# A change to a kernel

A Trainium2 kernel in raw Bass. Each change is traced through the code before it is run; then its result is given, and at the end why.

## The inputs

From the reference program:

~~~python
kernel_name = 'mk_vit_tower_cls_d1_tok_img512_r4_086c2f'
~~~

The reference program's inputs, by name, type and shape:

~~~text
x: float32 [64, 2, 104, 104]
cls_tok: float32 [1, 1, 128]
L0_tok_gamma: float32 [10, 104, 104]
L0_tok_beta: float32 [10, 104, 104]
L0_tok_W: float32 [128, 10, 8, 8]
L0_tok_b: float32 [128]
L0_attn_Wq: float32 [128, 128]
L0_attn_Wk: float32 [128, 128]
L0_attn_Wv: float32 [128, 128]
L0_attn_memory0: float32 [128, 128]
L0_ffn_W: float32 [7, 160, 160]
L0_ffn_b: float32 [7, 160]
~~~

## The kernel

This version passes the check below. Parts that the changes do not touch are left out, as marked.

~~~python
from contextlib import ExitStack
import concourse.bass as bass
from concourse import mybir
F32 = mybir.dt.float32
F32R = mybir.dt.float32r
ALU = mybir.AluOpType
ACT = mybir.ActivationFunctionType
AX = mybir.AxisListType
P = 128
B = 64
E = 128
S = 104
HALF = 4
N = S // (2 * HALF)
PATCHES = N * N
SHIFTS = 5
LR = 0.01
LN_EPS = 1e-5
TOK_EPS = 1e-7
PIXELS = 2 * SHIFTS * S * S
TILES = (PATCHES + 1) // 2
PER_GROUP = 4
GROUPS = (TILES + PER_GROUP - 1) // PER_GROUP
TOKENS = 2 * PER_GROUP
COLS = TOKENS * B
EARLY = 5
LEAD = 2
START = -LEAD * PER_GROUP
CONV_END = 71
ROW_SLOTS = 4
ROW = (N + N + 1) * B
RING = 2 * N
G_SLOTS = 10
VALUE_SLOTS = 8
STATE_SLOTS = 8
H_SLOTS = 5
H2_SLOTS = 6
OUT_SLOTS = 6
PRODUCTS = 3
TERM_ROWS = PRODUCTS * TOKENS * 2
STAT_CHUNKS = [(0, 16), (16, 16), (32, 20), (52, 16), (68, 16), (84, 12), (96, 8)]
STATS = [(0, 4, "mid", 3), (100, 4, "mid", 3), (0, 4, "edge", 2), (100, 4, "edge", 2),
         (4, 48, "edge", 3), (52, 44, "edge", 3), (96, 4, "edge", 3)] + [(4 * q, 4, "mid", 5) for q in range(1, 25)]
WQ, WK, WV, MEM, IDENT, SAME = range(6)
def tokens_of(g):
    return range(TOKENS * g, min(TOKENS * g + TOKENS, PATCHES))
def tiles_of(g):
    return range(PER_GROUP * g, min(PER_GROUP * g + PER_GROUP, TILES))
TOP, BOTTOM = 3, 1
LAST_ROW = N * (N - 1)
# ... lines 51 to 64 left out
def conv_items(g):
    return [(g, s, a, n) for s in range(SHIFTS) for a, n in pieces(g, s)]
LATE_ITEMS = [item for g in range(EARLY, GROUPS) for item in conv_items(g)]
LATE_COST = [n for _, _, _, n in LATE_ITEMS]
FIRST = (2, 2, 1, 1, 1, 1, 1, 1)
def late_item_step(i):
    if i < sum(FIRST):
        return START + next(k for k in range(len(FIRST)) if i < sum(FIRST[:k + 1]))
    return int(sum(LATE_COST[sum(FIRST):i]) / sum(LATE_COST[sum(FIRST):]) * CONV_END)
ITEM_STEPS = [late_item_step(i) for i in range(len(LATE_ITEMS))]
GROUP_STEP = {g: max(st for (gi, _, _, _), st in zip(LATE_ITEMS, ITEM_STEPS) if gi == g) for g in range(EARLY, GROUPS)}
def last_group_of_row(r):
    return (N * r + N - 1) // TOKENS
TAIL = PER_GROUP * (GROUPS - 4)
BACK = 4
def sum_step(t):
    return t - t % PER_GROUP + 1 + t % PER_GROUP // 2
def add_step(g):
    return PER_GROUP * g + 2 * PER_GROUP - 1
def affine_step(g):
    return add_step(g) + 1 + PER_GROUP
def finish_step(t):
    return affine_step(t // PER_GROUP) + 1 + t % PER_GROUP
LAST = GROUPS - 2
LAST_TILES = range(PER_GROUP * LAST, TILES)
EARLY_ROWS = 4
BY_SCALAR = ((2, 4), (3, 4), (4, 3), (4, 4))
ROW_4_TOKENS = {-7: (3, 0, 5), -6: (3, 5, 4), -4: (3, 9, 4), -3: (4, 0, 4), -2: (4, 4, 4), -1: (4, 8, 5)}
EARLY_TOKENS = TOKENS * EARLY
CORNER = 3 * N
def pool_scales(r, s):
    return SHIFTS * (r - 1) + s + 1 - len([at for at in BY_SCALAR if at <= (r, s)])
FIRST_SCALES = (-7, -5, -4, -3, -2)
def scale_step(r, s):
    if r == EARLY_ROWS:
        return FIRST_SCALES[s]
    g = last_group_of_row(r - 2)
    steps = [st for (gi, si, _, _), st in zip(LATE_ITEMS, ITEM_STEPS) if gi == g and si == s]
    return 1 + max(steps)
LATE_SCALES = [(r, s, scale_step(r, s)) for r in range(EARLY_ROWS, N) for s in range(SHIFTS)
               if (r, s) not in BY_SCALAR + ((N - 1, BOTTOM + 1),)]
def tower(nc, x_rows, x_windows, first_offsets, first_gamma, gamma, beta, weight, top_weight, last_row, smalls, bias, owners, cls_tok,
          out, parked):
    with ExitStack() as ctx:
        def sb(name, shape, dtype=F32):
            return ctx.enter_context(nc.sbuf_tensor(name, shape, dtype))
        def pb(name):
            return ctx.enter_context(nc.psum_tensor(name, [P, 512], F32))
        def sem(name):
            return ctx.enter_context(nc.semaphore(name))
# ... lines 115 to 164 left out
        last_var = sb("last_var", [P, PER_GROUP + 1])
# ... lines 166 to 175 left out
        conv_ps = [pb("conv0"), pb("conv1")]
        turn_ps = pb("turn")
        vr_ps = pb("vr_ps")
        first_ps = pb("first_ps")
        out_ps = pb("outs")
        dve_ps = pb("dve")
        second_ps = pb("second_ps")
# ... lines 183 to 241 left out
        g_ready = sem("g_ready")
# ... lines 243 to 253 left out
        vr_ready = sem("vr_ready")
        cls_state_done = sem("cls_state_done")
        first_done = sem("first_done")
        second_done = sem("second_done")
        state_ready = sem("state_ready")
        out_done = sem("out_done")
        h2_ready = sem("h2_ready")
        ln2_stats_ready = sem("ln2_stats_ready")
        ln2_mv_ready = sem("ln2_mv_ready")
# ... lines 263 to 266 left out
        last_three_ready = sem("last_three_ready")
        out_scaled = sem("out_scaled")
        pool_h2_ready = sem("pool_h2_ready")
        last_stored = sem("last_stored")
        def tile_no(t):
            return t + 2
        def states_to(t):
            return 1 + 2 * (t + 1)
        def gain_of(t):
            return ln2_gain[:, ln2_col(t):ln2_col(t) + 1]
        def shift_of(t):
            return ln2_shift[:, ln2_col(t):ln2_col(t) + 1]
        def out_bank(g):
            return {LAST - 1: turn_ps, LAST: conv_ps[0], LAST + 1: vr_ps}.get(g, out_ps)
        def turn_bank(g):
            return turn_ps if g <= LAST else conv_ps[0]
        def vr_bank(t):
            if t in (1, 3):
                return second_ps
            return conv_ps[1] if t >= TAIL + PER_GROUP and t % 2 == 0 else vr_ps
        def rho_of(t):
            return last_rstd[:, t - LAST_TILES[0]:t - LAST_TILES[0] + 1] if t in LAST_TILES else rstd[
                :, t // PER_GROUP, t % PER_GROUP:t % PER_GROUP + 1]
        def high_of(g):
            return last_high[:] if g > LAST else g_high[:, g % 2, 0:len(tiles_of(g)) * E]
        def low_of(g):
            return last_low[:] if g > LAST else g_low[:, g % 2, 0:len(tiles_of(g)) * E]
        def ln2_tiles(g):
            return LAST_TILES if g == LAST else tiles_of(g)
        def ln2_part(buf, g):
            return buf[:, g + BACK, PER_GROUP:PER_GROUP + len(ln2_tiles(g)) + (g == 0)]
        def banks_of(t):
            g = t // PER_GROUP
            if g == LAST - 1:
                return turn_ps, conv_ps[0]
            return (conv_ps[1], None) if g > LAST else (first_ps, second_ps)
        def ln2_col(t):
            return t if t < PER_GROUP else t + 1
        def ln2_cols(g):
            return ln2_col(ln2_tiles(g)[0]), ln2_col(ln2_tiles(g)[-1]) + (2 if g == 0 else 1)
        def last_cols(part):
            return (ln2_col(LAST_TILES[0]), ln2_col(LAST_TILES[3])) if part == 0 else (ln2_col(LAST_TILES[3]), ln2_col(TILES - 1) + 1)
        def last_part(buf, part):
            at = PER_GROUP + 3 * part
            return buf[:, LAST + BACK, at:at + 3 - part]
        def wait_scaled(eng, s, a, n):
            last = (a + n - 1) // N
            if a // N == 0:
                eng.wait_ge(scaled_first, s + 1)
            if a + n - 1 == CORNER:
                eng.wait_ge(corner_scaled, s + 1)
                last -= 1
            if (last, s) in BY_SCALAR:
                eng.wait_ge(scaled_by_scalar, BY_SCALAR.index((last, s)) + 1)
            elif last > 0:
                eng.wait_ge(scaled_rows, pool_scales(last, s))
        def wait_group(eng, g):
            if g < EARLY:
                eng.wait_ge(g_whole, g + 1)
            else:
                eng.wait_ge(g_ready, g + 1)
        def tile_of(buf, slots, t):
            at = (t % PER_GROUP) * E
            return buf[t // PER_GROUP % slots][:, at:at + E]
        def scale_shift(eng, r, s):
            offsets = (r if s < 3 else r - 1) % ROW_SLOTS
            right = N + (s - 1) % 2
            window = rows[:, r % ROW_SLOTS, 0:N] if s == 0 else rows[:, offsets, right:right + N]
            skip = 1 if r * N == CORNER else 0
            gains = gam_first[:, s] if r == 0 else gam[:, s, r * N + skip:r * N + N]
            if (r, s) == (N - 1, BOTTOM):
                gains = bottom[:, E:E + N]
            at = r % 2 * N
            return eng.tensor_tensor(scaled[:, s, at + skip:at + N], window[:, skip:N],
                                     gains.unsqueeze(2).to_broadcast([P, N - skip, B]), ALU.mult)
# ... lines 342 to 344 left out
            def load_row(r):
                if r >= ROW_SLOTS:
                    sp.wait_ge(scaled_rows, pool_scales(r - 3, SHIFTS - 1))
                    sp.wait_ge(scaled_by_scalar, len([at for at in BY_SCALAR if at[0] <= r - 3]))
                    if r - 3 >= CORNER // N:
                        sp.wait_ge(corner_scaled, SHIFTS)
                sp.dma_start(rows[:, r % ROW_SLOTS], x_windows[:, r]).then_inc(row_in[r % ROW_SLOTS], 16)
            def load_images(i):
                row, count = STAT_CHUNKS[i]
                sp.dma_start(images[:, row:row + count], x_rows[:, row:row + count]).then_inc(images_in[i], 16)
            def store(g):
                sp.wait_ge(result_ready, g + 1)
                count = len(tiles_of(g))
                block_of = result[g % OUT_SLOTS].rearrange("p (k e) -> p k e", e=E)
                for half in range(2):
                    sp.dma_start(out[:, bass.ds(1 + TOKENS * g + half, count, 2)],
                                 block_of[half * B:half * B + B, 0:count]).then_inc(stored[g % OUT_SLOTS], 16)
# ... lines 362 to 415 left out
        def _(pe):
            def conv(item):
                g, s, a, n = item
                if s == 0 and a == tokens_of(g)[0] and g >= 2:
                    pe.wait_ge(g_ready, g - 1)
                wait_scaled(pe, s, a, n)
                at, first = (a - tokens_of(g)[0]) * B, s == 0 and a == tokens_of(g)[0]
# ... lines 423 to 438 left out
            def conv_shifts(g, a, z):
                for item in conv_items(g):
                    if a <= item[1] < z:
                        conv(item)
            def late_conv(t, half):
                share = [i for i, st in enumerate(ITEM_STEPS) if st == t]
                mid = (len(share) + 1) // 2
                for i in share[:mid] if half == 0 else share[mid:]:
                    conv(LATE_ITEMS[i])
            def early(g):
                if g > 0:
                    pe.wait_ge(g_whole, g)
                    pe.wait_ge(h_ready, g)
                pe.matmul(turn_ps[:, 0:COLS], terms[:, g], own_scales[:], start=True, stop=True).then_inc(early_terms, 1)
            def turn(g):
                wait_group(pe, g)
                if 0 < g <= LAST:
                    pe.wait_ge(h_ready, g)
                for i in range(len(tiles_of(g))):
                    last = pe.transpose(turn_bank(g)[:, i * E:i * E + E], g_t[:, g % G_SLOTS, i * E:i * E + E],
                                        small[:, IDENT])
                last.then_inc(turned, 1)
            def vr(t):
                g, at = t // PER_GROUP, (t % PER_GROUP) * E
                pe.wait_ge(low_ready, g + 1)
                pe.wait_ge(vr_ready, tile_no(t) - (2 if t >= TAIL + PER_GROUP or 0 < t < PER_GROUP else 1))
                for i, (x, w) in enumerate(((low_of(g), w_high), (high_of(g), w_low), (high_of(g), w_high))):
                    last = pe.matmul(vr_bank(t)[:, 0:2 * E], x[:, at:at + E], w[:], start=(i == 0), stop=(i == 2))
                last.then_inc(vr_done, 1)
            def products(g):
                tiles = tiles_of(g)
                pe.wait_ge(vr_ready, tile_no(tiles[-1]))
                for t in tiles:
                    at, slot = (t % PER_GROUP) * E, t % VALUE_SLOTS
                    first_bank, second_bank = banks_of(t)
                    first = pe.matmul(first_bank[:, at:at + E], values[0:B, slot, 0], values[0:B, slot, 1], start=True,
                                      stop=True, skip_group_check=True)
                    if t < TILES - 1:
                        second = pe.matmul(second_bank[:, at:at + E], values[B:P, slot, 0], values[B:P, slot, 1], start=True,
                                           stop=True, skip_group_check=True)
                first.then_inc(first_done, len(tiles))
                if tiles[-1] < TILES - 1:
                    second.then_inc(second_done, len(tiles))
            def reads(g):
                tiles = tiles_of(g)
                for t in tiles:
                    at = (t % PER_GROUP) * E
                    pe.wait_ge(state_ready, min(states_to(t), states_to(TILES - 1) - 1))
                    for half in range(2 if t < TILES - 1 else 1):
                        a = half * B
                        last = pe.matmul(out_bank(g)[a:a + B, at:at + E], g_t[:, g % G_SLOTS, at + a:at + a + B],
                                         state[:, t % STATE_SLOTS, half], start=True, stop=True, skip_group_check=True)
                last.then_inc(out_done, len(tiles))
            def step(t):
                g, i = t // PER_GROUP, t % PER_GROUP
                if t == START:
                    late_conv(t, 0)
                if i == 0 and g + LEAD < GROUPS:
                    turn(g + LEAD)
                if t > START:
                    late_conv(t, 0)
                if t + PER_GROUP >= 0:
                    vr(t + PER_GROUP)
                if t == TAIL - 1:
                    turn(LAST)
                if i == 1 and g + LEAD + 1 < EARLY:
                    early(g + LEAD + 1)
                late_conv(t, 1)
                if i == 0 and g >= 0:
                    if g > 0:
                        pe.wait_ge(state_ready, states_to(t - 1))
                    products(g)
                    if g > 0:
                        pe.wait_ge(h2_ready, tile_no(t - PER_GROUP - 1))
                        reads(g - 1)
            def tail():
                g = TAIL // PER_GROUP
                pe.wait_ge(state_ready, states_to(TAIL - 1))
                products(g)
                turn(LAST + 1)
                vr(TAIL + 4)
                vr(TAIL + 5)
                pe.wait_ge(h2_ready, tile_no(TAIL - PER_GROUP - 1))
                reads(g - 1)
                vr(TAIL + 6)
                vr(TAIL + 7)
                pe.wait_ge(h_ready, GROUPS)
                products(g + 1)
                vr(TAIL + 8)
                vr(TAIL + 9)
                pe.wait_ge(out_scaled, PER_GROUP)
                reads(g)
                vr(TAIL + 10)
                vr(TAIL + 11)
                pe.wait_ge(state_ready, states_to(TAIL + 3))
                products(LAST)
                vr(TAIL + 12)
                products(LAST + 1)
                pe.wait_ge(state_ready, states_to(TAIL + 7))
                reads(g + 1)
                reads(LAST)
                reads(LAST + 1)
            pe.wait_ge(weight_in, 16)
            conv_shifts(0, 0, SHIFTS)
            pe.wait_ge(small_in, 16)
            pe.wait_ge(gamma_in, 16)
            pe.wait_ge(beta_in, 16)
            pe.wait_ge(ones_ready, 1)
            pe.wait_ge(owners_in, 32)
            for blk, ps in enumerate((turn_ps, second_ps)):
                count = P if blk == 0 else PATCHES - P
                for kind, table in enumerate((bet, gam)):
                    for s in range(SHIFTS):
# ... lines 552 to 558 left out
            pe.wait_ge(centered, 3)
            pe.matmul(out_ps[:, 0:E], wk_c[:], wq_c[:], start=True, stop=True, skip_group_check=True)
            pe.matmul(out_ps[:, E:2 * E], center[:], small[:, WV], start=True, stop=True,
                      skip_group_check=True).then_inc(products_done, 1)
            pe.matmul(first_ps[:, 0:E], wq_c[:], small[:, MEM], start=True, stop=False, skip_group_check=True)
            conv_shifts(1, 0, SHIFTS)
            pe.wait_ge(cls_t_ready, 1)
            pe.wait_ge(w_vr_ready, 2)
            pe.matmul(vr_ps[:, 0:2 * E], cls_t[:], w_vr[:], start=True, stop=True).then_inc(vr_done, 1)
            pe.wait_ge(table_low_ready, 2)
            pe.wait_ge(picks_ready, 2)
# ... lines 570 to 595 left out
            conv_shifts(EARLY - 1, 4, SHIFTS)
            pe.wait_ge(state_ready, 1)
            pe.matmul(out_ps[:, 0:E], cls_t[:], state[:, STATE_SLOTS - 1, 1], start=True,
                      stop=True).then_inc(out_done, 1)
# ... lines 600 to 603 left out
        def _(act):
            def group_out(g):
                cols = len(tokens_of(g)) * B
                if g < EARLY:
                    act.wait_ge(conv_step, SHIFTS * (g + 1))
                else:
                    act.wait_ge(group_done, g - EARLY + 1)
                if g >= G_SLOTS:
                    act.wait_ge(out_done, tile_no(tiles_of(g - G_SLOTS)[-1]))
                act.copy(g_t[:, g % G_SLOTS, 0:cols], conv_ps[g % 2][:, 0:cols]).then_inc(g_ready, 1)
            def scale_token(t, s):
                r, j = t // N, t % N
                window = rows[:, r % ROW_SLOTS, j] if s == 0 else rows[
                    :, (r if s < 3 else r - 1) % ROW_SLOTS, N + (s - 1) % 2 + j]
                return act.activation(scaled[:, s, t % RING], window, ACT.Identity, scale=gam[:, s, t:t + 1])
            def scale_here(r, s):
                for j in range(1 if r * N == CORNER else 0, N):
                    last = scale_part(r, s, j)
                last.then_inc(scaled_by_scalar, 1)
            def scale_part(r, s, j):
                act.wait_ge(row_in[r % ROW_SLOTS], 16 * (r // ROW_SLOTS + 1))
                act.wait_ge(gamma_in, 16)
                act.wait_ge(conv_step, SHIFTS * last_group_of_row(r - 2) + s + 1)
                return scale_token(r * N + j, s)
            def high(g):
                wait_group(act, g)
                if 2 <= g <= LAST:
                    act.wait_ge(vr_done, tile_no(tiles_of(g - 2)[-1]))
                act.copy(high_of(g), g_t[:, g % G_SLOTS, 0:len(tiles_of(g)) * E]).then_inc(high_ready, 1)
            def rows_out(g):
                act.wait_ge(turned, g + 1)
                if g >= H_SLOTS:
                    act.wait_ge(h2_ready, tile_no(tiles_of(g - H_SLOTS)[-1]))
                cols = len(tiles_of(g)) * E
                act.activation(h[g % H_SLOTS][:, 0:cols], turn_bank(g)[:, 0:cols], ACT.Identity,
                               scale=moments[:, 4:5]).then_inc(h_ready, 1)
            def values_out(t):
                act.wait_ge(vr_done, tile_no(t))
                act.wait_ge(rho_ready, min(t // PER_GROUP, LAST) + 2)
                act.activation(values[:, t % VALUE_SLOTS].rearrange("p a e -> p (a e)"), vr_bank(t)[:, 0:2 * E], ACT.Identity,
                               scale=rho_of(t)).then_inc(vr_ready, 1)
            def finish(t):
                g = t // PER_GROUP
                act.wait_ge(ln2_affine_ready, LAST + 2 if t in LAST_TILES[3:] else min(g, LAST) + 1)
                if t == tiles_of(g)[0] and g >= OUT_SLOTS:
                    act.wait_ge(stored[g % OUT_SLOTS], 32 * (g // OUT_SLOTS))
                return act.activation(tile_of(result, OUT_SLOTS, t), tile_of(h2, H2_SLOTS, t), ACT.Identity,
                                      scale=gain_of(t), bias=shift_of(t))
            def finish_next(t):
                last = finish(t)
                if t % PER_GROUP == PER_GROUP - 1:
                    last.then_inc(result_ready, 1)
            def out_copy(t):
                g, at = t // PER_GROUP, (t % PER_GROUP) * E
                act.wait_ge(out_done, tile_no(tiles_of(g)[-1]))
                act.activation(tile_of(h2, H2_SLOTS, t), out_bank(g)[:, at:at + E], ACT.Identity,
                               scale=rho_of(t)).then_inc(out_scaled, 1)
            def finish_cls():
                act.wait_ge(ln2_affine_ready, 1)
                act.activation(cls_result[:], cls_h2[:], ACT.Identity, scale=ln2_gain[:, PER_GROUP:PER_GROUP + 1],
                               bias=ln2_shift[:, PER_GROUP:PER_GROUP + 1])
            def step(t):
                g, i = t // PER_GROUP, t % PER_GROUP
                if i == 0 and g + LEAD < GROUPS:
                    high(g + LEAD)
                if t < 0 and i == 0:
                    rows_out(g + LEAD)
                if t + PER_GROUP >= 0:
                    values_out(t + PER_GROUP)
                if t >= 0 and i == 0 and g + LEAD < GROUPS:
                    rows_out(g + LEAD)
                if t in ROW_4_TOKENS:
                    s, first, count = ROW_4_TOKENS[t]
# ... lines 677 to 680 left out
                if t == finish_step(0):
                    finish_cls()
                for k in range(TILES):
                    if finish_step(k) == t < TAIL - 2:
                        finish_next(k)
                for done, st in GROUP_STEP.items():
                    if st == t:
                        group_out(done)
            def tail():
                rows_out(LAST)
                values_out(TAIL + 4)
                high(LAST)
                values_out(TAIL + 5)
                rows_out(LAST + 1)
                values_out(TAIL + 6)
                values_out(TAIL + 7)
                for t in range(TAIL - PER_GROUP, TAIL):
                    out_copy(t)
                high(LAST + 1)
                for t in range(TAIL - 15, TAIL - 12):
                    finish_next(t)
                for t in LAST_TILES[0:4]:
                    values_out(t)
                for t in range(TAIL, TAIL + 4):
                    out_copy(t)
                values_out(LAST_TILES[4])
                for t in range(TAIL - 12, TAIL - 8):
                    finish_next(t)
                for t in range(TAIL - 8, TAIL - 6):
                    finish_next(t)
                for t in range(TAIL + 4, TAIL + 8):
                    out_copy(t)
                for t in range(TAIL - 6, LAST_TILES[0]):
                    finish_next(t)
                act.wait_ge(stored[LAST % OUT_SLOTS], 32 * (LAST // OUT_SLOTS))
                finish(LAST_TILES[0])
                finish(LAST_TILES[1])
                finish(LAST_TILES[4]).then_inc(result_ready, 2)
                act.wait_ge(result_ready, LAST + 2)
                act.wait_ge(last_three_ready, 1)
                act.dma_start(out[:, bass.ds(2 + TOKENS * LAST, PER_GROUP, 2)],
                              result[LAST % OUT_SLOTS].rearrange("p (k e) -> p k e", e=E)[B:P]).then_inc(last_stored, 16)
            act.dma_start(cls_col[:], cls_tok.rearrange("(e o) -> e o", o=1)).then_inc(cls_in, 16)
            act.dma_start(cls_h[B:P], cls_tok.partition_broadcast(B)).then_inc(cls_in, 16)
            act.wait_ge(owners_zero, 1)
            act.dma_start(own[0:TERM_ROWS], owners).then_inc(owners_in, 16)
            act.dma_start(bias_row[0:1], bias.unsqueeze(0)).then_inc(owners_in, 16)
            act.wait_ge(zeros_ready, 1)
            act.copy(terms[:], zeros[:].unsqueeze(1).to_broadcast([P, GROUPS, E])).then_inc(terms_zero, 1)
            act.wait_ge(cls_in, 32)
            act.wait_ge(cls_padded, 1)
# ... lines 732 to 739 left out
            group_out(0)
            for blk, ps in enumerate((turn_ps, second_ps)):
                count = P if blk == 0 else PATCHES - P
                act.wait_ge(tables_done, blk + 1)
                act.copy(term_parts[0:count, blk, :, 0],
                         ps[0:count, 0:2 * E].rearrange("p (k e) -> p k e", e=E)).then_inc(table_high_ready, 1)
            act.wait_ge(products_done, 1)
            act.copy(w_vr[:, 0:E], out_ps[:, 0:E]).then_inc(w_vr_ready, 1)
            act.mul(w_vr[:, E:2 * E], out_ps[:, E:2 * E], LR).then_inc(w_vr_ready, 1)
            act.wait_ge(w_vr_ready, 2)
            act.copy(w_high[:], w_vr[:]).then_inc(w_high_ready, 1)
# ... lines 751 to 760 left out
            act.copy(terms[0:TERM_ROWS, 0:PER_GROUP], turn_ps[0:TERM_ROWS].rearrange("p (g e) -> p g e", e=E))
            act.copy(terms[0:TERM_ROWS, PER_GROUP], second_ps[0:TERM_ROWS, 0:E]).then_inc(early_rows_ready, 1)
            scale_here(2, 4)
            group_out(2)
            act.wait_ge(cls_state_done, 1)
            act.copy(state[:, STATE_SLOTS - 1, 1], first_ps[:, 0:E]).then_inc(state_ready, 1)
            act.wait_ge(row_in[CORNER // N], 16)
            for s in range(SHIFTS):
# ... lines 769 to 780 left out
        def _(dve):
            def whole(g):
                dve.wait_ge(early_terms, g + 1)
                dve.wait_ge(g_ready, g + 1)
                dve.tensor_tensor(g_t[:, g % G_SLOTS], turn_ps[:, 0:COLS], g_t[:, g % G_SLOTS],
                                  ALU.add).then_inc(g_whole, 1)
            def ln1_stats_of(t):
                g = t // PER_GROUP
                dve.wait_ge(h_ready, g + 1)
                op = dve.bn_stats(ln1_stats[:, t + 1], tile_of(h, H_SLOTS, t))
                if t == tiles_of(g)[-1]:
                    op.then_inc(ln1_stats_ready, 1)
            def first_state(t):
                dve.wait_ge(first_done, t + 1)
                if t >= STATE_SLOTS:
                    dve.wait_ge(out_done, tile_no(t - STATE_SLOTS))
                dve.wait_ge(state_ready, states_to(t - 1))
                at = (t % PER_GROUP) * E
                dve.tensor_tensor(state[:, t % STATE_SLOTS, 0], banks_of(t)[0][:, at:at + E], state[:, (t - 1) % STATE_SLOTS, 1],
                                  ALU.add).then_inc(state_ready, 1)
            def second_state(t):
                dve.wait_ge(second_done, t + 1)
                dve.wait_ge(state_ready, states_to(t) - 1)
                at = (t % PER_GROUP) * E
                dve.tensor_tensor(state[:, t % STATE_SLOTS, 1], banks_of(t)[1][:, at:at + E], state[:, t % STATE_SLOTS, 0],
                                  ALU.add).then_inc(state_ready, 1)
            def ln1_moments(tiles):
                dve.wait_ge(ln1_stats_ready, tiles[-1] // PER_GROUP + 2)
                for t in tiles:
                    last = dve.bn_aggr(ln1_mv[:, t + 1], ln1_stats[:, t + 1])
                last.then_inc(ln1_mv_ready, 1)
            def ln1_variance(tiles, to):
                a, z = tiles[0] + 1, tiles[-1] + 2
                dve.wait_ge(ln1_mv_ready, min(tiles[0] // PER_GROUP, LAST) + 2)
                dve.tensor_scalar(to, ln1_mv[:, a:z, 1], powers[:, 10:11], moments[:, 3:4], ALU.add,
                                  ALU.mult).then_inc(ln1_var_ready, 1)
            def add_out(t):
                g, at, a = t // PER_GROUP, (t % PER_GROUP) * E, P if t < TILES - 1 else B
                bank = out_bank(g)
                dve.wait_ge(out_done, tile_no(tiles_of(g)[-1]))
                if t % PER_GROUP == 0 and g >= H2_SLOTS:
                    dve.wait_ge(result_ready, g - H2_SLOTS + 1)
                dve.scalar_tensor_tensor(tile_of(h2, H2_SLOTS, t)[0:a], bank[0:a, at:at + E], rho_of(t)[0:a],
                                         tile_of(h, H_SLOTS, t)[0:a], ALU.mult, ALU.add).then_inc(h2_ready, 1)
            def ln2_stats_of(t):
                if TAIL - PER_GROUP <= t < LAST_TILES[0]:
                    dve.wait_ge(pool_h2_ready, t // PER_GROUP - TAIL // PER_GROUP + 2)
                else:
                    dve.wait_ge(h2_ready, tile_no(t if t < TAIL else t - 3 * PER_GROUP))
                dve.bn_stats(ln2_stats[:, ln2_col(t)], tile_of(h2, H2_SLOTS, t)).then_inc(ln2_stats_ready, 1)
            def finish_here(t):
                return dve.tensor_scalar(tile_of(result, OUT_SLOTS, t), tile_of(h2, H2_SLOTS, t), gain_of(t), shift_of(t),
                                         ALU.mult, ALU.add)
            def add_cls():
                dve.wait_ge(out_done, 1)
                dve.scalar_tensor_tensor(cls_h2[B:P], out_ps[B:P, 0:E], cls_rho[B:P], cls_h[B:P], ALU.mult,
                                         ALU.add).then_inc(h2_ready, 1)
            def cls_stats():
                dve.wait_ge(h2_ready, 1)
                dve.bn_stats(ln2_stats[:, PER_GROUP], cls_h2[:]).then_inc(ln2_stats_ready, 1)
            def group_stats(g):
                for t in tiles_of(g):
                    ln2_stats_of(t)
            def ln2_moments(g, part=0):
                a, z = ln2_cols(g) if g < LAST else last_cols(part)
                dve.wait_ge(ln2_stats_ready, z)
                for c in range(a, z):
                    last = dve.bn_aggr(ln2_mv[:, c], ln2_stats[:, c])
                last.then_inc(ln2_mv_ready, 1)
            def ln2_variance(g, part=0):
                a, z = ln2_cols(g) if g < LAST else last_cols(part)
                dve.wait_ge(ln2_mv_ready, g + 1 + part)
                to = ln2_part(var, g) if g < LAST else last_part(var, part)
                dve.tensor_scalar(to, ln2_mv[:, a:z, 1], LN_EPS, None, ALU.add).then_inc(ln2_var_ready, 1)
            def ln2_affine(g, part=0):
                a, z = ln2_cols(g) if g < LAST else last_cols(part)
                roots = ln2_part(rstd, g) if g < LAST else last_part(rstd, part)
                if g < LAST - BACK:
                    dve.wait_ge(rho_ready, g + BACK + 2)
                else:
                    dve.wait_ge(ln2_rstd_ready, g - (LAST - BACK) + 1 + part)
                dve.scalar_tensor_tensor(ln2_gain[:, a:z], unit[:, 0:z - a], 1.0, roots, ALU.mult, ALU.add)
                dve.scalar_tensor_tensor(ln2_shift[:, a:z], ln2_mv[:, a:z, 0], -1.0, roots, ALU.mult,
                                         ALU.mult).then_inc(ln2_affine_ready, 1)
            def step(t):
# ... lines 866 to 881 left out
                if t == -2:
                    cls_stats()
                for k in range(GROUPS):
                    if add_step(k) == t - 1:
                        group_stats(k)
                for k in range(GROUPS):
                    if add_step(k) == t:
                        for m in tiles_of(k):
                            add_out(m)
                for k in range(GROUPS):
                    if add_step(k) == t - 1:
                        ln2_moments(k)
                        ln2_variance(k)
                if i == 2 and ahead < GROUPS:
                    ln1_moments(tiles_of(ahead))
                    ln1_variance(tiles_of(ahead), var[:, ahead, 0:PER_GROUP])
                if i == 2 and ahead + 1 < EARLY:
                    whole(ahead + 1)
                for k in range(GROUPS):
                    if affine_step(k) == t:
                        ln2_affine(k)
            def tail():
                g = TAIL // PER_GROUP
                group_stats(g - 2)
                ln2_moments(g - 2)
                ln2_variance(g - 2)
                ln2_affine(g - 3)
                first_state(TAIL)
                ln1_stats_of(LAST_TILES[0])
                second_state(TAIL)
                ln1_stats_of(LAST_TILES[1])
                first_state(TAIL + 1)
                ln1_stats_of(LAST_TILES[2])
                second_state(TAIL + 1)
                ln1_stats_of(LAST_TILES[3])
                first_state(TAIL + 2)
                ln1_stats_of(LAST_TILES[4])
                second_state(TAIL + 2)
                ln1_moments(LAST_TILES)
                first_state(TAIL + 3)
                ln1_variance(LAST_TILES, last_var[:])
                second_state(TAIL + 3)
                ln2_affine(g - 2)
                first_state(TAIL + 4)
                second_state(TAIL + 4)
                first_state(TAIL + 5)
                second_state(TAIL + 5)
                ln2_stats_of(TAIL - 4)
                first_state(TAIL + 6)
                ln2_stats_of(TAIL - 3)
                second_state(TAIL + 6)
                ln2_stats_of(TAIL - 2)
                first_state(TAIL + 7)
                ln2_stats_of(TAIL - 1)
                second_state(TAIL + 7)
                ln2_moments(g - 1)
                ln2_variance(g - 1)
                first_state(LAST_TILES[0])
                second_state(LAST_TILES[0])
                ln2_stats_of(TAIL)
                first_state(LAST_TILES[1])
                ln2_stats_of(TAIL + 1)
                second_state(LAST_TILES[1])
                ln2_stats_of(TAIL + 2)
                first_state(LAST_TILES[2])
                ln2_stats_of(TAIL + 3)
                second_state(LAST_TILES[2])
                ln2_affine(g - 1)
                first_state(LAST_TILES[3])
                ln2_moments(g)
                second_state(LAST_TILES[3])
                ln2_variance(g)
                first_state(LAST_TILES[4])
                group_stats(g + 1)
                ln2_moments(g + 1)
                ln2_variance(g + 1)
                for t in LAST_TILES[0:3]:
                    add_out(t)
                for t in LAST_TILES[0:3]:
                    ln2_stats_of(t)
                ln2_moments(LAST, 0)
                ln2_variance(LAST, 0)
                for t in LAST_TILES[3:]:
                    add_out(t)
                for t in LAST_TILES[3:]:
                    ln2_stats_of(t)
                ln2_moments(LAST, 1)
                ln2_variance(LAST, 1)
                ln2_affine(g)
                ln2_affine(g + 1)
                ln2_affine(LAST, 0)
                dve.wait_ge(ln2_affine_ready, LAST + 1)
                dve.wait_ge(stored[LAST % OUT_SLOTS], 32 * (LAST // OUT_SLOTS))
                finish_here(LAST_TILES[2])
                ln2_affine(LAST, 1)
                dve.wait_ge(ln2_affine_ready, LAST + 2)
                finish_here(LAST_TILES[3]).then_inc(last_three_ready, 1)
            dve.memset(zeros[:], 0.0).then_inc(zeros_ready, 1)
            dve.memset(cls_t[:], 0.0).then_inc(cls_padded, 1)
            dve.memset(cls_h[0:B], 0.0)
            dve.memset(cls_h2[0:B], 0.0)
            dve.memset(scale_cols[:], 0.0).then_inc(scale_cols_zero, 1)
# ... lines 984 to 1007 left out
            dve.wait_ge(weight_means_ready, 2)
            dve.tensor_scalar(w_minus[:], w_mv[:, :, 0], -1.0, None, ALU.mult).then_inc(weight_means_ready, 1)
            dve.wait_ge(cls_in, 32)
            dve.bn_stats(ln1_stats[:, 0], cls_h[:]).then_inc(ln1_stats_ready, 1)
            dve.wait_ge(ln1_stats_ready, 1)
            dve.bn_aggr(ln1_mv[:, 0], ln1_stats[:, 0]).then_inc(ln1_mv_ready, 1)
            dve.wait_ge(ln1_mv_ready, 1)
            dve.tensor_scalar(cls_var[:], ln1_mv[:, 0, 1:2], LN_EPS, None, ALU.add).then_inc(ln1_var_ready, 1)
            dve.wait_ge(picks_ready, 1)
            for kind in range(2):
# ... lines 1018 to 1055 left out
            dve.wait_ge(image_sums_done, 1)
            dve.tensor_scalar(moments[:, 0:1], both[:, 0:1], 1.0 / PIXELS ** 2, None, ALU.mult).then_inc(stats_step, 1)
            dve.tensor_scalar(moments[:, 6:7], both[:, 0:1], -1.0 / PIXELS, None, ALU.mult).then_inc(stats_step, 1)
            dve.wait_ge(stats_step, 5)
            dve.tensor_scalar(moments[:, 2:3], both[:, 0:1], moments[:, 0:1], TOK_EPS, ALU.mult,
# ... lines 1061 to 1080 left out
        def _(pool):
            def scale(r, s):
                if s == 0:
                    pool.wait_ge(row_in[r % ROW_SLOTS], 16 * (r // ROW_SLOTS + 1))
                if r >= 2:
                    pool.wait_ge(conv_step, SHIFTS * last_group_of_row(r - 2) + s + 1)
                if (r, s) == (N - 1, BOTTOM):
                    pool.wait_ge(bottom_in, 16)
                scale_shift(pool, r, s).then_inc(scaled_rows, 2 if (r, s) == (N - 1, BOTTOM) else 1)
            def low(g):
                pool.wait_ge(high_ready, g + 1)
                pool.tensor_tensor(low_of(g), g_t[:, g % G_SLOTS, 0:len(tiles_of(g)) * E], high_of(g),
                                   ALU.subtract).then_inc(low_ready, 1)
            def power(g):
                back, cols = g - BACK, PER_GROUP
                pool.wait_ge(ln1_var_ready, g + 2)
                if back >= 0:
                    pool.wait_ge(ln2_var_ready, back + 1)
                    cols = 2 * PER_GROUP + (back == 0)
                pool.tensor_tensor(rstd[:, g, 0:cols], var[:, g, 0:cols], powers[:, 0:cols], ALU.pow).then_inc(rho_ready, 1)
            def add_outs(g):
                pool.wait_ge(out_scaled, tiles_of(g)[-1] - TAIL + PER_GROUP + 1)
                pool.tensor_tensor(h2[g % H2_SLOTS], h2[g % H2_SLOTS], h[g % H_SLOTS], ALU.add).then_inc(pool_h2_ready, 1)
            def ln2_power(g):
                pool.wait_ge(ln2_var_ready, g + 1)
                pool.tensor_tensor(ln2_part(rstd, g), ln2_part(var, g), powers[:, 0:PER_GROUP],
                                   ALU.pow).then_inc(ln2_rstd_ready, 1)
            def last_power(part):
                pool.wait_ge(ln2_var_ready, LAST + 1 + part)
                pool.tensor_tensor(last_part(rstd, part), last_part(var, part), powers[:, 0:3 - part],
                                   ALU.pow).then_inc(ln2_rstd_ready, 1)
            def step(t):
                g, i = t // PER_GROUP, t % PER_GROUP
                if i == 0 and g + LEAD < GROUPS:
                    low(g + LEAD)
                if i == 3 and g + LEAD < GROUPS:
                    power(g + LEAD)
                for r, s, st in LATE_SCALES:
                    if st == t:
                        scale(r, s)
            def tail():
                ln2_power(LAST - 4)
                low(LAST)
                pool.wait_ge(ln1_var_ready, LAST + 2)
                pool.tensor_tensor(last_rstd[:], last_var[:], powers[:, 0:PER_GROUP + 1], ALU.pow).then_inc(rho_ready, 1)
                low(LAST + 1)
                add_outs(TAIL // PER_GROUP - 1)
                ln2_power(LAST - 3)
                add_outs(TAIL // PER_GROUP)
                ln2_power(LAST - 2)
                add_outs(TAIL // PER_GROUP + 1)
                ln2_power(LAST - 1)
                last_power(0)
                last_power(1)
            pool.memset(powers[:, 0:9], -0.5)
            pool.memset(powers[:, 9:10], 0.5).then_inc(consts_ready, 1)
            for a, z in ((0, 2), (2, 4), (4, 5), (5, 6), (6, 7), (7, len(STATS))):
                _, n_rows, cols, w = STATS[a]
                count = n_rows * (S - 2 * HALF if cols == "mid" else 2 * HALF)
                pool.memset(stat_w[:, 0, 2 * a:2 * z], float(w * count // 2))
                last = pool.memset(stat_w[:, 1, 2 * a:2 * z], float(w))
            last.then_inc(consts_ready, 1)
            pool.wait_ge(gamma_in, 16)
            for r in range(1, EARLY_ROWS):
                for s in range(SHIFTS):
                    if r == 2 and s == 0:
                        pool.wait_ge(consts_ready, 2)
                        pool.wait_ge(ln1_var_ready, 1)
                        pool.tensor_tensor(cls_rho[:], cls_var[:], powers[:, 0:1], ALU.pow).then_inc(rho_ready, 1)
                    if r == EARLY_ROWS - 1 and s == 1:
                        pool.wait_ge(image_var_ready, 1)
                        pool.tensor_tensor(moments[:, 4:6], moments[:, 3:4].to_broadcast([P, 2]), powers[:, 8:10],
                                           ALU.pow).then_inc(image_power_ready, 1)
                    if (r, s) not in BY_SCALAR:
# ... lines 1155 to 1158 left out
def kernel(x, cls_tok, L0_tok_gamma, L0_tok_beta, L0_tok_W, L0_tok_b, L0_attn_Wq, L0_attn_Wk, L0_attn_Wv,
# ... lines 1160 to 1163 left out
    def windows(a):
        m = a.shape[0]
        a = a.reshape(m, 2, N, 2, HALF, N, 2, HALF)
        return a.transpose(3, 6, 1, 4, 7, 0, 2, 5).reshape(P, m, N, N)
# ... lines 1168 to 1189 left out
    arrays = {
# ... lines 1191 to 1201 left out
        "owners": np.tile(np.repeat(np.eye(TOKENS, dtype=np.float32), 2, axis=0), (PRODUCTS, 1)),
# ... lines 1203 to 1206 left out
    for name, a in arrays.items():
        in_map[name] = np.ascontiguousarray(a)
        args.append(nc.dram_tensor(name, in_map[name].shape, F32, kind="ExternalInput").ap())
    args.append(nc.dram_tensor("out", (B, PATCHES + 1, E), F32, kind="ExternalOutput").ap())
    args.append(nc.dram_tensor("parked", (PATCHES, 2, 2, E), F32, kind="Internal").ap())
# ... lines 1212 to 1214 left out
~~~

## The check

Each version is built for the chip and then run in the instruction-level simulator with its race detector on. The run must end, and the outputs must be finite and agree with the reference within bounds. A version can fail by a data race, a semaphore race, a deadlock, NaN or inf, wrong values, a read of memory that it has not written, or a refusal by the build. The simulator fills memory that was never written with NaN and refuses most reads of bytes that still belong to an earlier tile. The race detector takes semaphore waits and drains, with what follows from them, as order. Queue order serves between TensorE's matmuls and transposes, except in the row-tile case below; on another engine it does not order a compute instruction's write after an earlier compute instruction's read, whatever the distance. It also counts as data races, when nothing orders them, two engines on one PSUM bank and 32-partition quadrant, reads included; two matmuls from different row tiles of one tiling mode into one bank and quadrant; and two Pool instructions in which different Q7 cores both read or both write the same 16 partitions, the cores being counted from each operand's start partition. A wait on an engine's compute instruction covers its earlier compute instructions. Most reads of SBUF or PSUM bytes last written under another tensor's name are refused, padding included.

## Change 1, to the kernel above

~~~diff
--- before.py
+++ after.py
@@ -513,15 +513,15 @@
                         reads(g - 1)
             def tail():
                 g = TAIL // PER_GROUP
+                vr(TAIL + 4)
                 pe.wait_ge(state_ready, states_to(TAIL - 1))
                 products(g)
                 turn(LAST + 1)
-                vr(TAIL + 4)
                 vr(TAIL + 5)
+                vr(TAIL + 6)
+                vr(TAIL + 7)
                 pe.wait_ge(h2_ready, tile_no(TAIL - PER_GROUP - 1))
                 reads(g - 1)
-                vr(TAIL + 6)
-                vr(TAIL + 7)
                 pe.wait_ge(h_ready, GROUPS)
                 products(g + 1)
                 vr(TAIL + 8)
@@ -533,9 +533,9 @@
                 pe.wait_ge(state_ready, states_to(TAIL + 3))
                 products(LAST)
                 vr(TAIL + 12)
-                products(LAST + 1)
                 pe.wait_ge(state_ready, states_to(TAIL + 7))
                 reads(g + 1)
+                products(LAST + 1)
                 reads(LAST)
                 reads(LAST + 1)
             pe.wait_ge(weight_in, 16)
@@ -690,15 +690,15 @@
                 rows_out(LAST)
                 values_out(TAIL + 4)
                 high(LAST)
+                rows_out(LAST + 1)
                 values_out(TAIL + 5)
-                rows_out(LAST + 1)
                 values_out(TAIL + 6)
                 values_out(TAIL + 7)
+                for t in range(TAIL - 15, TAIL - 12):
+                    finish_next(t)
                 for t in range(TAIL - PER_GROUP, TAIL):
                     out_copy(t)
                 high(LAST + 1)
-                for t in range(TAIL - 15, TAIL - 12):
-                    finish_next(t)
                 for t in LAST_TILES[0:4]:
                     values_out(t)
                 for t in range(TAIL, TAIL + 4):
@@ -706,11 +706,9 @@
                 values_out(LAST_TILES[4])
                 for t in range(TAIL - 12, TAIL - 8):
                     finish_next(t)
-                for t in range(TAIL - 8, TAIL - 6):
-                    finish_next(t)
                 for t in range(TAIL + 4, TAIL + 8):
                     out_copy(t)
-                for t in range(TAIL - 6, LAST_TILES[0]):
+                for t in range(TAIL - 8, LAST_TILES[0]):
                     finish_next(t)
                 act.wait_ge(stored[LAST % OUT_SLOTS], 32 * (LAST // OUT_SLOTS))
                 finish(LAST_TILES[0])
@@ -926,49 +924,49 @@
                 second_state(TAIL + 4)
                 first_state(TAIL + 5)
                 second_state(TAIL + 5)
+                first_state(TAIL + 6)
                 ln2_stats_of(TAIL - 4)
-                first_state(TAIL + 6)
+                second_state(TAIL + 6)
                 ln2_stats_of(TAIL - 3)
-                second_state(TAIL + 6)
+                first_state(TAIL + 7)
                 ln2_stats_of(TAIL - 2)
-                first_state(TAIL + 7)
+                second_state(TAIL + 7)
                 ln2_stats_of(TAIL - 1)
-                second_state(TAIL + 7)
+                first_state(LAST_TILES[0])
                 ln2_moments(g - 1)
+                second_state(LAST_TILES[0])
                 ln2_variance(g - 1)
-                first_state(LAST_TILES[0])
-                second_state(LAST_TILES[0])
+                first_state(LAST_TILES[1])
                 ln2_stats_of(TAIL)
-                first_state(LAST_TILES[1])
+                second_state(LAST_TILES[1])
                 ln2_stats_of(TAIL + 1)
-                second_state(LAST_TILES[1])
+                first_state(LAST_TILES[2])
                 ln2_stats_of(TAIL + 2)
-                first_state(LAST_TILES[2])
+                second_state(LAST_TILES[2])
                 ln2_stats_of(TAIL + 3)
-                second_state(LAST_TILES[2])
-                ln2_affine(g - 1)
                 first_state(LAST_TILES[3])
                 ln2_moments(g)
                 second_state(LAST_TILES[3])
                 ln2_variance(g)
                 first_state(LAST_TILES[4])
+                ln2_affine(g - 1)
                 group_stats(g + 1)
                 ln2_moments(g + 1)
                 ln2_variance(g + 1)
                 for t in LAST_TILES[0:3]:
                     add_out(t)
+                ln2_affine(g)
                 for t in LAST_TILES[0:3]:
                     ln2_stats_of(t)
                 ln2_moments(LAST, 0)
                 ln2_variance(LAST, 0)
                 for t in LAST_TILES[3:]:
                     add_out(t)
+                ln2_affine(g + 1)
                 for t in LAST_TILES[3:]:
                     ln2_stats_of(t)
                 ln2_moments(LAST, 1)
                 ln2_variance(LAST, 1)
-                ln2_affine(g)
-                ln2_affine(g + 1)
                 ln2_affine(LAST, 0)
                 dve.wait_ge(ln2_affine_ready, LAST + 1)
                 dve.wait_ge(stored[LAST % OUT_SLOTS], 32 * (LAST // OUT_SLOTS))
@@ -1125,10 +1123,10 @@
                 pool.tensor_tensor(last_rstd[:], last_var[:], powers[:, 0:PER_GROUP + 1], ALU.pow).then_inc(rho_ready, 1)
                 low(LAST + 1)
                 add_outs(TAIL // PER_GROUP - 1)
+                add_outs(TAIL // PER_GROUP)
                 ln2_power(LAST - 3)
-                add_outs(TAIL // PER_GROUP)
+                add_outs(TAIL // PER_GROUP + 1)
                 ln2_power(LAST - 2)
-                add_outs(TAIL // PER_GROUP + 1)
                 ln2_power(LAST - 1)
                 last_power(0)
                 last_power(1)
~~~

### Trace

1. Hunks in diff order.
 - PE tail: `vr(TAIL + 4)` goes ahead of the state wait, `products(g)` and `turn(LAST + 1)`; `vr(TAIL + 6)`, `vr(TAIL + 7)` go ahead of `reads(g - 1)`. Banks conv1, vr_ps, out_ps; semaphores low_ready, vr_ready, vr_done.
 - PE tail: `products(LAST + 1)` moves after `reads(g + 1)`. Banks conv1, turn_ps.
 - ACT tail: `rows_out(LAST + 1)` before `values_out(TAIL + 5)`; three `finish_next` before the `out_copy` loop; two `finish_next` after a later one.
 - DVE tail: `ln2_stats_of` and `ln2_moments(g - 1)` slide by one state, `ln2_variance(g - 1)` by two; `ln2_affine(g - 1)`, `(g)`, `(g + 1)` move.
 - Pool tail: `add_outs` ahead of `ln2_power`.

2. Constants. N = 13, PATCHES = 169, TILES = 85, GROUPS = 22, TAIL = 72, LAST = 20, g = 18. Group 21 has one token and one tile, 84. Bank of vr(76): `return conv_ps[1] if t >= TAIL + PER_GROUP and t % 2 == 0 else vr_ps`, so conv1.

3. Who used conv1 last before vr(76)? Group 21's convolution is odd, and `act.copy(g_t[:, g % G_SLOTS, 0:cols], conv_ps[g % 2][:, 0:cols]).then_inc(g_ready, 1)` reads conv1 in `group_out(21)`. In the old order vr(76) followed `turn(LAST + 1)`, whose `wait_group(eng, 21)` is `eng.wait_ge(g_ready, 22)`: that covered the read. The new order puts vr(76) before it. Does another wait cover it?

4. When does ACT issue group_out(21)? The body of `pieces` is left out, but the last item has one token, and `late_item_step` gives int((T-1)/T * 71). For any T of at least 71 this is 70. Late tokens times shifts are 129 * 5 = 645 at full coverage, less the first ten items of at most 8 tokens, so T is in the hundreds. GROUP_STEP[21] = 70. In ACT's `step(70)`, `values_out(t + PER_GROUP)` is values_out(74), and the `group_out(done)` loop is at the end, after it.

5. vr(76)'s waits. `pe.wait_ge(low_ready, g + 1)` is 20, given by Pool's low(19) at step 68, which rests on high(19) of ACT step 68. `pe.wait_ge(vr_ready, tile_no(t) - (2 ...))` is 78 - 2 = 76, and values_out(74) brings vr_ready to 76. That covers ACT only through values_out(74), which precedes group_out(21).

6. PE waits just before. In PE `step(70)` the last conv items of group 21 are issued. In `step(71)`, vr(75) waits vr_ready 77 - 1 = 76, again values_out(74). `turn(LAST)` waits g_ready 21 (group 20) and h_ready 20, rows_out(19) at ACT step 68. i = 3, so no products or reads. vr(76) then comes next. No wait reaches g_ready 22 or any ACT instruction after group_out(21); values_out(75) is not awaited.

7. Consequence. group_out(21) can start only after the conv matmuls end, then copies conv1[:, 0:64]; vr(76) writes conv1[:, 0:256] with only vr(75) and turn(20) between. TensorE program order orders vr(76) after the convolution, not after ACT's read. The Trainium skill's PSUM page states that a TensorE write and a ScalarE read on one bank and quadrant at once collide, and that hardware does not arbitrate. The pair is unordered by semaphores, a data race on the same bytes as well.

8. vr(77..79). vr(78) waits values_out(76), vr(79) waits values_out(77); ACT issues both before its out_copy loop, and neither needs reads(17). rows_out(21) waits turned 22, from turn(21), which does not need values_out(77). No cycle.

9. products(21) later: it writes conv1 after vr_ready 86, so after values_out(84). ACT reaches values_out(84) before out_copy(76), so reads(19) does not block it. first_state(84) waits out_done 78, given by reads(19), which PE issues first. Closed.

10. DVE and Pool. ln2_affine(17) waits ln2_rstd_ready 2, after add_outs(18), which wants out_scaled 8: out_copy(72..75), ahead of any finish needing affine(17). add_outs(19) wants 12: out_copy(76..79), preceded by finish of tiles 60..63, needing only ln2_affine_ready 16 from ln2_affine(15). ln2_affine(18) then waits 3, supplied after add_outs(19). add_out(80) wants result_ready 15, tile 59, finished earlier. No deadlock appears.

11. Weighing: one fault stands, conv1 written by vr(76) with group_out(21)'s read unordered, because the g_ready 22 wait now comes after it. The detector judges by semaphore order, so it is met whatever the timing. The forecast is a data race.

Verdict before the run: it fails with a data race (chance of passing: 5 in 100).

### Result

The version failed with a data race.

~~~text
PsumBankConflict: PSUM bank conflict (core 0): PE WRITE(conv1) and the earlier Activation READ(conv1) both use PSUM bank 1, partitions 0-31, and nothing orders them: the earlier instruction is Activation instruction #272 and engine PE is only synchronized with Activation instructions through #271.
Prior Instruction I-2601 : ACT TensorCopy wait:S[out_done]>=49 out=[dt.float32@g_t_set+512:[[5120, 128], [1, 64]]] in=[dt.float32@conv1_set:[[512, 128], [1, 64]]]  update:S[g_ready]++1
Current Instruction I-1696 :  PE Matmult wait:S[vr_ready]>=76 out=[dt.float32@conv1_set:[[512, 128], [1, 256]]] in=[dt.float32r@w_high_set:[[256, 128], [1, 256]], dt.float32r@g_low_set+512:[[1024, 128], [1, 128]]] start_tensor_calc=True stop_tensor_calc=False tile_size=(128, 128) tile_position=(0, 0) 
~~~

## Trying a fix

Steps 3 and 7 already found this fault: I-1696 is the first matmul of `vr(TAIL + 4)`, and I-2601, Activation #272, is `group_out(21)` reading conv1. PE knows Activation only through #271. The moved `vr` needs `g_ready` at `GROUPS` directly before it.

~~~diff
--- before.py
+++ after.py
@@ -514,4 +514,5 @@
             def tail():
                 g = TAIL // PER_GROUP
+                pe.wait_ge(g_ready, GROUPS)
                 vr(TAIL + 4)
                 pe.wait_ge(state_ready, states_to(TAIL - 1))
~~~

The count of 22 on `g_ready` arrives only with the copy out of conv1, so `vr(76)` follows that read. The copy needs the finished convolution and `out_done` at 49, both earlier than the PE tail, so no cycle arises. Later conv1 writers wait through `vr_ready`. The moved reads, affines and `add_outs` showed no cycle when followed; a second race hidden in the tail, or in left-out lines, is the remaining risk. Chance of passing: 90 in 100.

The patched version passed the check.

The pass confirms that with the wait added the read of conv1 is ordered before `vr(TAIL + 4)`, and that no deadlock or second race shows; the patched version was not run on a chip. The patch cures the fault and keeps every moved line. It gives up only the overlap of `vr(TAIL + 4)` with `group_out(21)`, which the race did not allow. The try says that the moved `vr` needs `g_ready` at `GROUPS`. That wait is sufficient but is not the only choice: a wait for `vr_ready` at 77 would also cover the read, and so would putting `vr(TAIL + 4)` back after `products(g)`. No hunk was tested alone.

## Why change 1 failed

The check's rule decides: two engines on one PSUM bank and quadrant must be ordered, reads included. Before the change two waits ahead of `vr(TAIL + 4)` covered the read: vr_ready 77 in `products(g)`, given by values_out(75), which ACT issues after group_out(21), and g_ready 22 in `turn(LAST + 1)`.

A chip can be harmed: the Trainium skill's PSUM page says such accesses are not arbitrated and return wrong data when they overlap, and an early overwrite would lose the convolution. How often they would meet is not run.

The trace in hindsight. The forecast before the run was right. Steps 5 and 6 decided it and hold: vr(76) waits vr_ready 76, which values_out(74) meets, and nothing between reaches group_out(21). Step 3 credits the old order to the g_ready 22 wait; `products(g)` with vr_ready 77 covered the read as well. Step 4's step 70 rests on `pieces`, left out, as does step 7's "only vr(75) and turn(20) between"; the message agrees with the order of step 4. The first run stopped at the conflict and left steps 8 to 10 open; the patched version ran to its end with the same moves, which bears out their finding of no deadlock. Step 10's "needing only" is too strong: in `finish`, tile 60 opens group 15, so it also waits for `stored[3]` at 64, the stores of groups 3 and 9. That changes nothing in the verdict.

To carry over. When a matmul into a shared PSUM bank is moved ahead of other TensorE work, list every wait in the work it passes, and check that the waits left ahead of it, its own and the earlier ones, still cover the other engines' earlier reads and writes of that bank and quadrant.
